# A change to a kernel

A Trainium2 kernel in Tile for eight cores. Each change is traced through the code before it is run; then its result is given, and at the end why.

## The inputs

From the reference program:

~~~python
kernel_name = 'mk_flamingo_gated_d1_seqx_r8_6c934b'
~~~

The reference program's inputs, by name, type and shape, before any split over the cores:

~~~text
x: bfloat16 [16, 128, 256]
ctx_2048: bfloat16 [16, 128, 256]
mask_Bx1x2048_fk1: bfloat16 [16, 1, 256]
g_xattn: bfloat16 [1]
g_ffn: bfloat16 [1]
L0_xattn_Wq: bfloat16 [128, 128]
L0_xattn_bq: bfloat16 [128]
L0_xattn_Wk: bfloat16 [128, 128]
L0_xattn_bk: bfloat16 [128]
L0_xattn_Wv: bfloat16 [128, 128]
L0_xattn_bv: bfloat16 [128]
L0_ffn_W_gate: bfloat16 [16, 256]
L0_ffn_W_qkv: bfloat16 [768, 256]
~~~

## The kernel

This version passes the check below.

~~~python
import math
from concourse import bass, mybir
from concourse.masks import make_identity
F32 = mybir.dt.float32
BF16 = mybir.dt.bfloat16
U32 = mybir.dt.uint32
ALU = mybir.AluOpType
ACTF = mybir.ActivationFunctionType
AX = mybir.AxisListType
ENG = mybir.EngineType
CORES = ("core_a", "core_b", "hbm")
def input_shard_spec():
    return {
        "x": (CORES, None, None),
        "ctx_2048": (CORES, None, None),
        "mask_Bx1x2048_fk1": (CORES, None, None),
    }
def kernel(tc, ins, outs):
    nc = tc.nc
    out = outs[0]
    x, ctx, msk = ins["x"], ins["ctx_2048"], ins["mask_Bx1x2048_fk1"]
    with (
        tc.sbuf_pool(name="const", bufs=1) as cp,
        tc.sbuf_pool(name="work", bufs=2) as wp,
        tc.sbuf_pool(name="probs", bufs=4) as pp,
        tc.psum_pool(name="ps_s", bufs=2) as ps_s,
        tc.psum_pool(name="ps_o", bufs=2) as ps_o,
        tc.psum_pool(name="ps_m", bufs=2) as ps_m,
    ):
        sched = tc.manual_schedule(engines={ENG.PE, ENG.Activation, ENG.DVE, ENG.Pool, ENG.SP})
        sched.__enter__()
        x_sb = cp.tile([128, 2, 256], BF16, name="x_sb")
        c_sb = cp.tile([128, 2, 256], BF16, name="c_sb")
        w3 = cp.tile([128, 3, 128], BF16, name="w3")
        wl = cp.tile([98, 256], BF16, name="wl")
        bvrow = cp.tile([1, 128], BF16, name="bvrow")
        cbf = cp.tile([128, 8], BF16, name="cbf")
        ident = cp.tile([128, 128], BF16, name="ident")
        def col(ap):
            return ap.rearrange("(p a) -> p a", a=1)
        with nc.allow_non_contiguous_dma(reason="columns"):
            nc.sync.dma_start(out=x_sb[:, 0, :], in_=x[0])
            nc.scalar.dma_start(out=w3[:, 1, :], in_=ins["L0_xattn_Wk"][:, :])
            nc.scalar.dma_start(out=c_sb[:, 0, :], in_=ctx[0])
            nc.sync.dma_start(out=w3[:, 0, :], in_=ins["L0_xattn_Wq"][:, :])
            nc.sync.dma_start(out=cbf[:, 0:1], in_=col(ins["L0_xattn_bk"][:]))
            nc.sync.dma_start(out=cbf[:, 1:2], in_=col(ins["L0_xattn_bq"][:]))
            nc.scalar.preload_act_table_set("natural_log_exp_and_others")
            nc.sync.dma_start(out=w3[:, 2, :], in_=ins["L0_xattn_Wv"][:, :])
            nc.sync.dma_start(out=cbf[:, 2:6], in_=msk[:, :, :].rearrange("b a (s p) -> p (b a s)", p=128))
            nc.sync.dma_start(out=bvrow[0:1], in_=ins["L0_xattn_bv"][:].rearrange("(a f) -> a f", a=1))
            nc.sync.dma_start(out=c_sb[:, 1, :], in_=ctx[1])
            nc.sync.dma_start(out=x_sb[:, 1, :], in_=x[1])
            nc.sync.dma_start(out=cbf[:, 6:7], in_=col(ins["g_xattn"][:]).to_broadcast([128, 1]))
            nc.sync.dma_start(out=cbf[:, 7:8], in_=col(ins["g_ffn"][:]).to_broadcast([128, 1]))
            pid = nc.sync.partition_id()
            for a in range(3):
                nc.sync.dma_start(out=wl[32 * a : 32 * a + 32, :],
                                  in_=ins["L0_ffn_W_qkv"][bass.ds(pid * 32 + 256 * a, 32), :])
            nc.sync.dma_start(out=wl[96:98, :], in_=ins["L0_ffn_W_gate"][bass.ds(pid * 2, 2), :])
        make_identity(nc, ident[:])
        pad = cp.tile([128, 128], BF16, name="pad")
        nc.vector.memset(pad[:], 0.0)
        spare = ps_m.tile([128, 128], F32, tag="m", name="spare")
        def warm_up(n):
            for _ in range(n):
                nc.tensor.matmul(spare[:], lhsT=pad[:], rhs=pad[:], start=True, stop=True)
        warm_up(22)
        ones = cp.tile([1, 128], BF16, name="ones")
        nc.vector.memset(ones[:], 1.0)
        eps = cp.tile([128, 1], F32, name="eps")
        nc.vector.memset(eps[:], 1e-5)
        half = cp.tile([128, 1], F32, name="half")
        nc.vector.memset(half[:], -0.5)
        mcol = cp.tile([128, 1], BF16, name="mcol")
        nc.vector.memset(mcol[:], 1.0 / 256)
        def band(name, width, n):
            groups = 128 // (width * n)
            sel = cp.tile([128, n, groups], F32, name=name + "_s")
            nc.gpsimd.memset(sel[:], 1.0)
            for base, cm in ((0, 1), (width - 1, -1)):
                nc.gpsimd.affine_select(
                    out=sel[:], in_=sel[:], compare_op=ALU.is_ge, fill=0.0, base=base,
                    pattern=[[-width * cm, n], [-width * n * cm, groups]], channel_multiplier=cm,
                )
            m = cp.tile([128, n], F32, name=name)
            nc.vector.tensor_reduce(out=m[:], in_=sel[:], axis=AX.X, op=ALU.add)
            return m
        jmask = band("jmask", 8, 4)
        gmask = band("gmask", 32, 4)
        vmask = band("vmask", 16, 2)
        neg = cp.tile([128, 128], BF16, name="neg")
        nc.gpsimd.memset(neg[:], 0.0)
        nc.gpsimd.affine_select(
            out=neg[:], in_=neg[:], compare_op=ALU.is_ge, fill=-1.0e30, base=0,
            pattern=[[1, 128]], channel_multiplier=-1,
        )
        iota16 = cp.tile([128, 16], F32, name="iota16")
        nc.gpsimd.iota(iota16[:], pattern=[[1, 16]], base=0, channel_multiplier=0,
                       allow_small_or_imprecise_dtypes=True)
        vsh = [cp.tile([128, 17], BF16, name=f"vsh{b}") for b in range(2)]
        for b in range(2):
            nc.gpsimd.memset(vsh[b][:], 1.0)
        xn = cp.tile([128, 2, 256], BF16, name="xn")
        qm = cp.tile([128, 4, 2, 256], BF16, name="qm")
        km = cp.tile([128, 4, 2, 256], BF16, name="km")
        vT = cp.tile([128, 2, 2, 16, 9], BF16, name="vT")
        w3T = cp.tile([128, 3, 128], BF16, name="w3T")
        cols = cp.tile([128, 8], F32, name="cols")
        qbias = cp.tile([128, 4], F32, name="qbias")
        kbias = cp.tile([128, 4], F32, name="kbias")
        gt = cp.tile([128, 2], F32, name="gt")
        tmg = cp.tile([128, 4], F32, name="tmg")
        xt_in = cp.tile([128, 2, 2, 128], BF16, name="xt_in")
        def bn(b):
            st = cp.tile([128, 6], F32, name=f"st{b}")
            mv = cp.tile([128, 2], F32, name=f"mv{b}")
            nc.vector.bn_stats(out=st[:], in_=x_sb[:, b, :])
            nc.vector.bn_aggr(out=mv[:], in_=st[:])
            return mv
        def normed(b, mv, rs):
            nc.vector.tensor_scalar(out=xn[:, b, :], in0=x_sb[:, b, :], scalar1=mv[:, 0:1], scalar2=rs[:],
                                    op0=ALU.subtract, op1=ALU.mult)
        mv0 = bn(0)
        ln0 = cp.tile([128, 1], F32, name="ln0")
        rs0 = cp.tile([128, 1], F32, name="rs0")
        nc.scalar.activation(out=ln0[:], in_=mv0[:, 1:2], func=ACTF.Ln, bias=eps[:])
        nc.scalar.activation(out=rs0[:], in_=ln0[:], func=ACTF.Exp, scale=-0.5)
        pw = ps_m.tile([128, 3, 128], BF16, tag="m", name="pw")
        nc.tensor.transpose(pw[:, 1, :], w3[:, 1, :], ident[:])
        nc.vector.tensor_copy(w3T[:, 1, :], pw[:, 1, :])
        nc.tensor.transpose(pw[:, 0, :], w3[:, 0, :], ident[:])
        nc.vector.tensor_copy(w3T[:, 0, :], pw[:, 0, :])
        warm_up(4)
        pk0 = ps_o.tile([128, 256], F32, tag="o", name="pk0")
        nc.tensor.matmul(pk0[:], lhsT=w3T[:, 1, :], rhs=c_sb[:, 0, :], start=True, stop=True)
        warm_up(3)
        normed(0, mv0, rs0)
        nc.vector.tensor_copy(cols[:, 0:2], cbf[:, 0:2])
        nc.vector.tensor_scalar(out=qbias[:], in0=gmask[:], scalar1=cols[:, 1:2], scalar2=None, op0=ALU.mult)
        nc.vector.tensor_scalar(out=kbias[:], in0=jmask[:], scalar1=cols[:, 0:1], scalar2=None, op0=ALU.mult)
        pq0 = ps_o.tile([128, 256], F32, tag="o", name="pq0")
        nc.tensor.matmul(pq0[:], lhsT=w3T[:, 0, :], rhs=xn[:, 0, :], start=True, stop=True)
        def mask_dve(out, ps, bias, mask):
            nc.vector.tensor_scalar(out=out, in0=ps, scalar1=bias, scalar2=mask, op0=ALU.add, op1=ALU.mult)
        mask_dve(km[:, 0, 0, :], pk0[:], cols[:, 0:1], jmask[:, 0:1])
        warm_up(10)
        nc.scalar.activation(out=qm[:, 1, 0, :], in_=pq0[:], func=ACTF.Identity, bias=qbias[:, 1:2], scale=gmask[:, 1:2])
        mask_dve(qm[:, 0, 0, :], pq0[:], cols[:, 1:2], gmask[:, 0:1])
        nc.scalar.activation(out=km[:, 1, 0, :], in_=pk0[:], func=ACTF.Identity, bias=kbias[:, 1:2], scale=jmask[:, 1:2])
        mask_dve(km[:, 2, 0, :], pk0[:], cols[:, 0:1], jmask[:, 2:3])
        mask_dve(km[:, 3, 0, :], pk0[:], cols[:, 0:1], jmask[:, 3:4])
        def late_queries():
            for g in (2, 3):
                mask_dve(qm[:, g, 0, :], pq0[:], cols[:, 1:2], gmask[:, g : g + 1])
        def v_weights():
            nc.tensor.transpose(pw[:, 2, :], w3[:, 2, :], ident[:])
            nc.vector.tensor_copy(w3T[:, 2, :], pw[:, 2, :])
            nc.vector.tensor_copy(cols[:, 2:8], cbf[:, 2:8])
        def v_project(b):
            pv = ps_m.tile([128, 2, 128], F32, tag="m", name="pv")
            for s in range(2):
                nc.tensor.matmul(pv[:, s, :], lhsT=c_sb[:, b, 128 * s : 128 * s + 128], rhs=w3T[:, 2, :],
                                 start=True, stop=False)
                nc.tensor.matmul(pv[:, s, :], lhsT=ones[0:1, 0:128], rhs=bvrow[0:1, :], start=False, stop=True)
            for s in range(2):
                mc = cols[:, 2 + 2 * b + s : 3 + 2 * b + s]
                nc.vector.tensor_scalar(out=vT[:, b, s, :, 0:8], in0=pv[:, s, :].rearrange("p (h d) -> p h d", d=8),
                                        scalar1=mc, scalar2=None, op0=ALU.mult)
                nc.gpsimd.tensor_copy(vT[:, b, s, :, 8], mc.to_broadcast([128, 16]))
        def gates():
            nc.scalar.activation(out=gt[:], in_=cols[:, 6:8], func=ACTF.Exp, scale=2.0)
            nc.vector.tensor_scalar(out=gt[:], in0=gt[:], scalar1=1.0, scalar2=None, op0=ALU.add)
            nc.vector.reciprocal(gt[:], gt[:])
            nc.vector.tensor_scalar(out=gt[:], in0=gt[:], scalar1=-2.0, scalar2=1.0, op0=ALU.mult, op1=ALU.add)
            nc.vector.tensor_scalar(out=tmg[:], in0=cols[:, 2:6], scalar1=gt[:, 0:1], scalar2=None, op0=ALU.mult)
        rs1 = cp.tile([128, 1], F32, name="rs1")
        def norm1():
            mv1 = bn(1)
            ve = cp.tile([128, 1], F32, name="ve")
            nc.vector.tensor_scalar(out=ve[:], in0=mv1[:, 1:2], scalar1=1e-5, scalar2=None, op0=ALU.add)
            nc.gpsimd.tensor_tensor(out=rs1[:], in0=ve[:], in1=half[:], op=ALU.pow)
            return mv1
        q1 = cp.tile([128, 256], BF16, name="q1")
        k1 = cp.tile([128, 256], BF16, name="k1")
        def keys1():
            pk = ps_m.tile([128, 256], F32, tag="m", name="pk1")
            nc.tensor.matmul(pk[:], lhsT=w3T[:, 1, :], rhs=c_sb[:, 1, :], start=True, stop=True)
            nc.vector.tensor_scalar(out=k1[:], in0=pk[:], scalar1=cols[:, 0:1], scalar2=None, op0=ALU.add)
            for j in range(4):
                nc.vector.tensor_scalar(out=km[:, j, 1, :], in0=k1[:], scalar1=jmask[:, j : j + 1], scalar2=None,
                                        op0=ALU.mult)
        def queries1():
            pq = ps_m.tile([128, 256], F32, tag="m", name="pq1")
            nc.tensor.matmul(pq[:], lhsT=w3T[:, 0, :], rhs=xn[:, 1, :], start=True, stop=True)
            nc.vector.tensor_scalar(out=q1[:], in0=pq[:], scalar1=cols[:, 1:2], scalar2=None, op0=ALU.add)
            for g in range(4):
                nc.vector.tensor_scalar(out=qm[:, g, 1, :], in0=q1[:], scalar1=gmask[:, g : g + 1], scalar2=None,
                                        op0=ALU.mult)
        def x_transposes():
            pt = ps_m.tile([128, 2, 2, 128], BF16, tag="m", name="ptx")
            for b in range(2):
                for ct in range(2):
                    nc.tensor.transpose(pt[:, b, ct, :], x_sb[:, b, 128 * ct : 128 * ct + 128], ident[:])
            nc.vector.tensor_copy(xt_in[:], pt[:])
        wpart = cp.tile([128, 2, 98], BF16, name="wpart")
        wall = cp.tile([128, 8, 2, 98], BF16, name="wall")
        ws = cp.tile([98, 1], F32, name="ws")
        wc = cp.tile([98, 256], BF16, name="wc")
        def fw_centre():
            nc.vector.tensor_reduce(out=ws[:], in_=wl[:], axis=AX.X, op=ALU.add)
            nc.vector.tensor_scalar(out=ws[:], in0=ws[:], scalar1=-1.0 / 256, scalar2=None, op0=ALU.mult)
            nc.vector.tensor_scalar(out=wc[:], in0=wl[:], scalar1=ws[:], scalar2=None, op0=ALU.add)
        def fw_transposes():
            pt = ps_m.tile([128, 2, 128], BF16, tag="m", name="pt")
            for ct in range(2):
                nc.tensor.transpose(pt[:, ct, 0:98], wc[:, 128 * ct : 128 * ct + 128], ident[0:98, 0:98])
            nc.vector.tensor_copy(wpart[:], pt[:, :, 0:98])
        def fw_gather():
            with tc.collective(replica_groups=[list(range(8))], shared_outs=[wall[:]], sems=1) as cc:
                (recv,) = cc.sems
                inc = cc.remote_dma_broadcast_einops(wall[:].rearrange("p r t f -> p r (t f)"),
                                                     wpart[:].rearrange("p t f -> p (t f)"),
                                                     remote_sem=recv, repeat="R p f -> S p R f")
                cc.wait_inc(recv, inc, acquire=[wall[:]])
        every = [cp.tile([128, 8, 256], BF16, name=f"every{b}") for b in range(2)]
        mine = [cp.tile([128, 256], BF16, name=f"mine{b}") for b in range(2)]
        class Box:
            pass
        units = []
        for b in range(2):
            for pr in range(2):
                for j in range(4):
                    u = Box()
                    u.b, u.pr, u.j = b, pr, j
                    units.append(u)
        po = {}
        at = [cp.tile([128, 2, 16, 8], BF16, name=f"at{b}") for b in range(2)]
        xT = [cp.tile([128, 2, 128], BF16, name=f"xT{b}") for b in range(2)]
        def scores(u):
            u.sc = ps_s.tile([128, 2, 512], F32, tag="s", name="sc")
            for s in range(2):
                for gi in range(2):
                    g = 2 * u.pr + gi
                    nc.tensor.matmul(u.sc[:, gi, 256 * s : 256 * s + 256], lhsT=km[:, u.j, u.b, 128 * s : 128 * s + 128],
                                     rhs=qm[:, g, u.b, :], start=True, stop=True)
        def expo(u):
            u.p = pp.tile([128, 2, 2, 256], BF16, tag="p", name="p")
            nc.scalar.activation(out=u.p[:].rearrange("p g s t -> p (g s t)"),
                                 in_=u.sc[:].rearrange("p g f -> p (g f)"),
                                 func=ACTF.Exp, scale=1.0 / math.sqrt(8.0))
        def values(u):
            if u.j == 0:
                po[u.b, u.pr] = ps_o.tile([128, 2, 8, 9], F32, tag="o", name="po")
            o = po[u.b, u.pr]
            for gi in range(2):
                hl = 4 * gi + u.j
                for tt in range(2):
                    for s in range(2):
                        nc.tensor.matmul(
                            o[:, tt, hl, :], lhsT=u.p[:, gi, s, 128 * tt : 128 * tt + 128],
                            rhs=vT[:, u.b, s, 8 * u.pr + hl, :], start=(s == 0), stop=(s == 1),
                        )
            if u.j == 3:
                rc = wp.tile([128, 2, 8], F32, tag="rc", name="rc")
                hs = slice(8 * u.pr, 8 * u.pr + 8)
                nc.vector.reciprocal(rc[:], o[:, :, :, 8])
                nc.vector.tensor_tensor(out=rc[:], in0=rc[:],
                                        in1=tmg[:, 2 * u.b : 2 * u.b + 2].unsqueeze(2).to_broadcast([128, 2, 8]), op=ALU.mult)
                nc.vector.tensor_tensor(out=at[u.b][:, :, hs, :], in0=o[:, :, :, 0:8],
                                        in1=rc[:].unsqueeze(3).to_broadcast([128, 2, 8, 8]), op=ALU.mult)
                cs = slice(64 * u.pr, 64 * u.pr + 64)
                nc.vector.tensor_tensor(out=xT[u.b][:, :, cs], in0=at[u.b][:, :, hs, :].rearrange("p t h d -> p t (h d)"),
                                        in1=xt_in[:, u.b, :, cs], op=ALU.add)
        ff = [Box(), Box()]
        def f_square(b):
            f = ff[b]
            f.sq = cp.tile([128, 2, 128], BF16, name=f"sq{b}")
            if b == 1:
                nc.scalar.activation(out=f.sq[:], in_=xT[b][:], func=ACTF.Square)
            else:
                nc.gpsimd.tensor_tensor(out=f.sq[:], in0=xT[b][:], in1=xT[b][:], op=ALU.mult)
        def f_gate(b):
            f = ff[b]
            sq = f.sq
            f.pg = ps_m.tile([128, 18], F32, tag="m", name="pg")
            for ct in range(2):
                nc.tensor.matmul(f.pg[:, 0:16], lhsT=xT[b][:, ct, :], rhs=wall[:, :, ct, 96:98], start=(ct == 0), stop=(ct == 1))
            f.pkv = ps_o.tile([128, 2, 16, 16], F32, tag="o", name="pkv")
            def kv(a):
                for ct in range(2):
                    nc.tensor.matmul(f.pkv[:, a].rearrange("p h d -> p (h d)"), lhsT=xT[b][:, ct, :],
                                     rhs=wall[:, :, ct, 32 + 32 * a : 64 + 32 * a], start=(ct == 0), stop=(ct == 1))
            kv(0)
            for ct in range(2):
                nc.tensor.matmul(f.pg[:, 16:17], lhsT=xT[b][:, ct, :], rhs=mcol[:], start=(ct == 0), stop=(ct == 1))
            for ct in range(2):
                nc.tensor.matmul(f.pg[:, 17:18], lhsT=sq[:, ct, :], rhs=mcol[:], start=(ct == 0), stop=(ct == 1))
            f.pq = ps_m.tile([128, 256], F32, tag="m", name="pqn")
            for ct in range(2):
                nc.tensor.matmul(f.pq[:], lhsT=xT[b][:, ct, :], rhs=wall[:, :, ct, 0:32].rearrange("p (g f) e -> p f g e", f=2), start=(ct == 0), stop=(ct == 1))
            kv(1)
        def f_pick(b):
            f = ff[b]
            m8 = cp.tile([128, 8], F32, name=f"m8{b}")
            nc.vector.max(out=m8[:], in_=f.pg[:, 0:16])
            i8 = cp.tile([128, 8], U32, name=f"i8{b}")
            nc.vector.max_index(out=i8[:], in_max=m8[:], in_values=f.pg[:, 0:16])
            f.ind = cp.tile([128, 16], BF16, name=f"ind{b}")
            nc.vector.tensor_scalar(out=f.ind[:], in0=iota16[:], scalar1=i8[:, 0:1], scalar2=None, op0=ALU.is_equal)
            st = cp.tile([128, 2], F32, name=f"s2{b}")
            nc.vector.tensor_copy(st[:], f.pg[:, 16:18])
            nv = cp.tile([128, 1], F32, name=f"nv{b}")
            nc.vector.scalar_tensor_tensor(out=nv[:], in0=st[:, 0:1], scalar=st[:, 0:1], in1=st[:, 1:2],
                                           op0=ALU.mult, op1=ALU.subtract)
            f.rs = cp.tile([128, 1], F32, name=f"rsf{b}")
            if b == 1:
                ln = cp.tile([128, 1], F32, name=f"lnf{b}")
                nc.scalar.activation(out=ln[:], in_=nv[:], func=ACTF.Ln, bias=eps[:], scale=-1.0)
                nc.scalar.activation(out=f.rs[:], in_=ln[:], func=ACTF.Exp, scale=-0.5)
            else:
                nc.vector.tensor_scalar(out=nv[:], in0=nv[:], scalar1=-1.0, scalar2=1e-5, op0=ALU.mult, op1=ALU.add)
                nc.gpsimd.tensor_tensor(out=f.rs[:], in0=nv[:], in1=half[:], op=ALU.pow)
            qn = cp.tile([128, 256], BF16, name=f"qn{b}")
            f.qn = qn
            if b == 1:
                nc.scalar.copy(qn[:], f.pq[:])
            indb = f.ind[:].unsqueeze(2).to_broadcast([128, 16, 16])
            f.indb = indb
            ksel = cp.tile([128, 16, 16], BF16, name=f"ksel{b}")
            ks = cp.tile([128, 16], BF16, name=f"ks{b}")
            nc.vector.tensor_tensor(out=ksel[:], in0=f.pkv[:, 0], in1=indb, op=ALU.mult)
            with nc.allow_low_precision(reason="one nonzero term"):
                nc.vector.tensor_reduce(out=ks[:], in_=ksel[:].rearrange("p h d -> p d h"), axis=AX.X, op=ALU.add)
            ksr = cp.tile([128, 8, 16], BF16, name=f"ksr{b}")
            nc.vector.tensor_copy(ksr[:], ks[:].unsqueeze(1).to_broadcast([128, 8, 16]))
            f.ksr = ksr
            if b == 0:
                nc.vector.tensor_copy(qn[:], f.pq[:])
            f.dr = cp.tile([128, 128], BF16, name=f"dr{b}")
            nc.vector.tensor_scalar(out=f.dr[:], in0=ident[:], scalar1=f.rs[:], scalar2=None, op0=ALU.mult)
            f.m8 = m8
        def f_keys(b):
            f = ff[b]
            pks = ps_m.tile([128, 128], BF16, tag="m", name="pks")
            nc.tensor.transpose(pks[:], f.ksr[:].rearrange("p r d -> p (r d)"), ident[:])
            f.ksT = cp.tile([128, 128], BF16, name=f"ksT{b}")
            nc.vector.tensor_copy(f.ksT[:], pks[:])
        def f_heads(b):
            f = ff[b]
            pqT = ps_m.tile([128, 2, 128], F32, tag="m", name="pqT")
            for hf in range(2):
                nc.tensor.matmul(pqT[:, hf, :], lhsT=f.qn[:, 128 * hf : 128 * hf + 128], rhs=f.dr[:], start=True, stop=True)
            f.qT = cp.tile([128, 2, 2, 128], BF16, name=f"qT{b}")
            for v in range(2):
                if b == 1 and v == 1:
                    nc.scalar.activation(out=f.qT[:, v], in_=pqT[:], func=ACTF.Copy, scale=vmask[:, v : v + 1])
                else:
                    nc.vector.tensor_scalar(out=f.qT[:, v], in0=pqT[:], scalar1=vmask[:, v : v + 1], scalar2=None,
                                            op0=ALU.mult)
            f.rs4 = cp.tile([128, 1], F32, name=f"rs4{b}")
            nc.vector.tensor_scalar(out=f.rs4[:], in0=f.rs[:], scalar1=0.25, scalar2=None, op0=ALU.mult)
            f.ng = cp.tile([128, 1], F32, name=f"ng{b}")
            nc.vector.tensor_scalar(out=f.ng[:], in0=f.m8[:, 0:1], scalar1=-1.0, scalar2=f.rs[:], op0=ALU.mult, op1=ALU.mult)
        def f_vsel(b):
            f = ff[b]
            vsel = cp.tile([128, 16, 16], F32, name=f"vsel{b}")
            f.vs = cp.tile([128, 16], F32, name=f"vs{b}")
            nc.vector.tensor_tensor(out=vsel[:], in0=f.pkv[:, 1], in1=f.indb, op=ALU.mult)
            nc.vector.tensor_reduce(out=f.vs[:], in_=vsel[:].rearrange("p h d -> p d h"), axis=AX.X, op=ALU.add)
        def f_share(b):
            f = ff[b]
            eg = cp.tile([128, 16], F32, name=f"eg{b}")
            se = cp.tile([128, 1], F32, name=f"se{b}")
            nc.scalar.activation(out=eg[:], in_=f.lg[:], func=ACTF.Exp, bias=f.ng[:], scale=f.rs[:], accum_out=se[:])
            t1 = cp.tile([128, 1], F32, name=f"t1{b}")
            nc.vector.reciprocal(t1[:], se[:])
            nc.vector.tensor_scalar(out=t1[:], in0=t1[:], scalar1=f.rs[:], scalar2=gt[:, 1:2], op0=ALU.mult, op1=ALU.mult)
            nc.vector.tensor_scalar(out=vsh[b][:, 0:16], in0=f.vs[:], scalar1=t1[:], scalar2=None, op0=ALU.mult)
        def f_save(b):
            f = ff[b]
            f.lg = cp.tile([128, 16], F32, name=f"lgs{b}")
            nc.vector.tensor_copy(f.lg[:], f.pg[:, 0:16])
        def f_residual(b):
            f = ff[b]
            px = ps_m.tile([128, 256], F32, tag="m", name="px")
            for tt in range(2):
                nc.tensor.matmul(px[:, 128 * tt : 128 * tt + 128], lhsT=at[b][:, tt].rearrange("p h d -> p (h d)"),
                                 rhs=ident[:], start=True, stop=True)
            f.x1 = cp.tile([128, 256], F32, name=f"x1{b}")
            nc.vector.tensor_tensor(out=f.x1[:], in0=px[:], in1=x_sb[:, b, :], op=ALU.add)
        def f_scores(b, u):
            f = ff[b]
            f.sc = ps_s.tile([128, 2, 512], F32, tag="s", name="sf")
            for gi in range(2):
                nc.tensor.matmul(f.sc[:, gi, :], lhsT=ident[:],
                                 rhs=neg[:].unsqueeze(1).to_broadcast([128, 4, 128]), start=True, stop=True)
            for v in range(2):
                for gi in range(2):
                    g = 2 * u + gi
                    nc.tensor.matmul(f.sc[:, gi, 256 * v : 256 * v + 256],
                                     lhsT=f.ksT[32 * g : 32 * g + 32, :],
                                     rhs=f.qT[32 * g : 32 * g + 32, v].rearrange("p a q -> p (a q)"),
                                     start=False, stop=True, skip_group_check=True)
            return f.sc
        def f_exp(b, sc):
            f = ff[b]
            p = pp.tile([128, 2, 2, 2, 128], BF16, tag="p", name="pf")
            nc.scalar.activation(out=p[:].rearrange("p g v a q -> p (g v a q)"),
                                 in_=sc[:].rearrange("p g f -> p (g f)"), func=ACTF.Exp, scale=f.rs4[:])
            return p
        def f_values(b, u, p):
            f = ff[b]
            py = ps_o.tile([128, 8, 17], F32, tag="o", name="py")
            for gi in range(2):
                for hf in range(2):
                    for v in range(2):
                        hl = 4 * gi + 2 * hf + v
                        nc.tensor.matmul(py[:, hl, :], lhsT=p[:, gi, v, hf, :], rhs=vsh[b][:], start=True, stop=True)
            ry = wp.tile([128, 8], F32, tag="ry", name="ry")
            nc.vector.reciprocal(ry[:], py[:, :, 16])
            y = wp.tile([128, 8, 16], F32, tag="y", name="y")
            nc.vector.tensor_tensor(out=y[:], in0=py[:, :, 0:16], in1=ry[:].unsqueeze(2).to_broadcast([128, 8, 16]),
                                    op=ALU.mult)
            cs = slice(128 * u, 128 * u + 128)
            nc.vector.tensor_tensor(out=mine[b][:, cs], in0=f.x1[:, cs], in1=y[:].rearrange("p h d -> p (h d)"), op=ALU.add)
        def gather(b):
            with tc.collective(replica_groups=[list(range(8))], shared_outs=[every[b][:]], sems=1) as cc:
                (recv,) = cc.sems
                inc = cc.remote_dma_broadcast_einops(every[b][:], mine[b][:], remote_sem=recv, repeat="R p f -> S p R f")
                cc.wait_inc(recv, inc, acquire=[every[b][:]])
            nc.sync.dma_start(out=out[:, :, :].rearrange("(r k) p f -> k p r f", k=2)[b], in_=every[b][:])
        box = Box()
        def do_norm1():
            box.mv1 = norm1()
        after = {
            0: [v_weights, late_queries, do_norm1],
            1: [lambda: v_project(0)],
            2: [lambda: normed(1, box.mv1, rs1), x_transposes],
            3: [keys1, gates],
            4: [queries1, fw_centre],
            5: [fw_transposes, fw_gather],
            6: [lambda: v_project(1)],
            8: [lambda: f_square(0)],
            9: [lambda: f_gate(0)],
            10: [lambda: f_save(0), lambda: f_pick(0)],
            11: [lambda: f_keys(0), lambda: f_vsel(0)],
            12: [lambda: f_heads(0)],
            13: [lambda: f_residual(0)],
        }
        n, done = len(units), 0
        scores(units[0])
        for i in range(n):
            if i + 1 < n:
                scores(units[i + 1])
            expo(units[i])
            while done < i - (1 if i > 5 else 2) + 1:
                values(units[done])
                done += 1
            for fn in after.get(i, ()):
                fn()
        s00 = f_scores(0, 0)
        p00 = f_exp(0, s00)
        values(units[n - 1])
        f_square(1)
        f_gate(1)
        s01 = f_scores(0, 1)
        f_share(0)
        f_save(1)
        f_pick(1)
        f_keys(1)
        f_heads(1)
        p01 = f_exp(0, s01)
        s10 = f_scores(1, 0)
        p10 = f_exp(1, s10)
        s11 = f_scores(1, 1)
        f_vsel(1)
        f_share(1)
        f_values(0, 0, p00)
        f_values(0, 1, p01)
        p11 = f_exp(1, s11)
        f_residual(1)
        f_values(1, 0, p10)
        f_values(1, 1, p11)
        sched.__exit__(None, None, None)
        gather(0)
        gather(1)
~~~

## The check

Each version is built for the chip and then run in the instruction-level simulator with its race detector on. The run must end, and the outputs must be finite and agree with the reference within bounds. A version can fail by a data race, a semaphore race, a deadlock, NaN or inf, wrong values, a read of memory that it has not written, or a refusal by the build. The simulator fills memory that was never written with NaN and refuses most reads of bytes that still belong to an earlier tile. Tile gives a tile its slot at its first write; tiles of one tag take their slots in the order in which the code first writes them, while other ready work may be reordered; a deadlock over slots is found when the kernel is built.

## Change 1, to the kernel above

~~~diff
--- before.py
+++ after.py
@@ -437,16 +437,17 @@
             0: [v_weights, late_queries, do_norm1],
             1: [lambda: v_project(0)],
             2: [lambda: normed(1, box.mv1, rs1), x_transposes],
-            3: [keys1, gates],
+            3: [keys1],
             4: [queries1, fw_centre],
-            5: [fw_transposes, fw_gather],
-            6: [lambda: v_project(1)],
+            5: [gates],
+            6: [fw_transposes, fw_gather],
+            7: [lambda: v_project(1)],
             8: [lambda: f_square(0)],
             9: [lambda: f_gate(0)],
             10: [lambda: f_save(0), lambda: f_pick(0)],
             11: [lambda: f_keys(0), lambda: f_vsel(0)],
-            12: [lambda: f_heads(0)],
-            13: [lambda: f_residual(0)],
+            13: [lambda: f_heads(0)],
+            14: [lambda: f_residual(0)],
         }
         n, done = len(units), 0
         scores(units[0])
@@ -459,9 +460,9 @@
                 done += 1
             for fn in after.get(i, ()):
                 fn()
+        values(units[n - 1])
         s00 = f_scores(0, 0)
         p00 = f_exp(0, s00)
-        values(units[n - 1])
         f_square(1)
         f_gate(1)
         s01 = f_scores(0, 1)
~~~

### Trace

1. The diff, hunk by hunk.
 - `3:` loses `gates`. It touches `cols`, `gt`, `tmg` (SBUF, pool `const`).
 - `5:` now holds `gates`; `fw_transposes, fw_gather` go to `6:`. They touch `wc`, `wpart`, `wall`, tag `m`, and the collective's `recv`.
 - `v_project(1)` goes from `6:` to `7:`. It touches tag `m` and `vT[:, 1]`.
 - `f_heads(0)` goes from 12 to 13 and `f_residual(0)` from 13 to 14. They touch tag `m`, `f.qT`, `f.rs4`, `f.ng`, `f.x1`.
 - `values(units[n - 1])` moves ahead of `f_scores(0, 0)` and `f_exp(0, s00)`. It touches tags `o`, `s`, `p`, `rc`.

2. The loop by hand. The bound is `done < i - (1 if i > 5 else 2) + 1`, so for i up to 5 it is `done < i - 1`.
 - i=0 and 1: no `values`.
 - i=2: unit 0. i=3: unit 1. i=4: unit 2. i=5: `done < 4`, so unit 3.
 - i=6: `done < 6`, so units 4 and 5. i=7: unit 6. i=8: unit 7. From there unit i-1, so i=15 gives unit 14.
 - The `after.get(i, ())` functions run after the `values` calls of the same trip.

3. Does `gates` still precede every reader of its outputs? Its last line writes `tmg`: `nc.vector.tensor_scalar(out=tmg[:], in0=cols[:, 2:6], scalar1=gt[:, 0:1]...)`. The reader is in `values` under `if u.j == 3`: `in1=tmg[:, 2 * u.b : 2 * u.b + 2].unsqueeze(2)...`. Units run over b, pr, j, so units 3, 7, 11 and 15 have j=3. Unit 3 (b=0, pr=0) has its `values` in trip i=5.

4. Does any other line fill `tmg` earlier? `tmg = cp.tile([128, 4], F32, name="tmg")` only declares it; no memset or DMA names it. In the old order `gates` ran at the end of trip 3, two trips before unit 3's read. Now trip 5 issues `values(units[3])` first, with its DVE `tensor_tensor` reading `tmg[:, 0:2]`, and `gates` only afterwards.

5. Could scheduling turn the order round? Both instructions run on DVE, whose queue the Trainium skill calls strict FIFO, and the read is traced before the write. Dependencies follow traced order, so the pair is a write-after-read: the write waits for the read. No traced producer exists for unit 3's read. `tmg` has not even had the first write that would give it a slot. The read meets bytes nobody wrote, on every schedule.

6. Does `gt` suffer likewise? `gt[:, 1:2]` is read in `f_share`, after the loop, and `cols[:, 6:8]` is filled in `v_weights` at trip 0. Those reads are in order; only `tmg` is early.

7. `fw_gather` at 6 against its reader: `wall` is first read in `f_gate(0)` at 9. `wc` comes from trip 4 and `wpart` from `fw_transposes` just before. The `cc.wait_inc(recv, inc, acquire=[wall[:]])` still precedes the matmuls, so this is in order.

8. `v_project(1)` at 7: `vT[:, 1]` is first read by unit 8, whose `values` runs at i=9. Two trips of margin remain.

9. `f_heads(0)` at 13 needs `f.qn`, `f.dr`, `f.rs` and `f.m8` from 10, all written. `f.ksT` and `f.qT` are first needed by `f_scores(0, 0)` after the loop. Tag `m` (2 bufs) takes `pks` at 11, `pqT` at 13, `px` at 14; each is drained by copies in its own function. No cycle appears.

10. `values(units[15])` ahead of `f_scores(0, 0)`: `u.p` was written by `expo(units[15])` in trip 15, and `po[1, 1]` was opened by unit 12 at i=13. Tag `s`: `sf` reuses a slot that `expo` has already read. Tag `p` has 4 bufs; units 12 to 15 are consumed before `p00`. It closes, and `xT[1]` is complete before `f_square(1)`.

11. Weighing: the rest of the reordering holds. Unit 3's read of `tmg` in trip 5 precedes its only writer, `gates`, on every schedule. The forecast is a read of never-written memory; NaN spreading into `at` would be only a consequence of it.

Verdict before the run: it reads memory that it has not written, or goes out of bounds (chance of passing: 3 in 100).

### Result

The version read memory that it had not written, or went out of bounds.

~~~text
concourse.bass_interp.WorkerFailure: Worker process crashed during simulation: 1 (exit code 1), 2 (exit code 1), 3 (exit code 1), 4 (exit code 1), 5 (exit code 1), 6 (exit code 1), 7 (exit code 1), 8 (exit code 1)
Worker 1 raised RuntimeError: Attempt to read data for sbuf tensor tmg_216 (id: 37) accessed memory that's uninitialized
(The other workers' errors are in this exception's `raised`, and on stderr.)
~~~

## Trying a fix

Steps 3 to 5 found this fault: `tmg_216` is the `tmg` tile that `values(units[3])` reads in trip 5, before `gates` of that trip writes it. The error is from worker 1, and all eight workers exited. A repair must run `gates` by the end of trip 4, still one trip later than originally.

~~~diff
--- before.py
+++ after.py
@@ -439,6 +439,5 @@
             2: [lambda: normed(1, box.mv1, rs1), x_transposes],
             3: [keys1],
-            4: [queries1, fw_centre],
-            5: [gates],
+            4: [queries1, fw_centre, gates],
             6: [fw_transposes, fw_gather],
             7: [lambda: v_project(1)],
~~~

At the end of trip 4 `gates` finds `cols[:, 2:8]` filled in trip 0, and its last DVE line precedes the `tmg` read of unit 3 in trip 5. It uses no PSUM slot and adds no instruction. The moved `fw_gather`, `v_project(1)`, `f_heads(0)` and last `values` have not yet been shown to work by a run, but each producer and slot release still comes first in the code. A hidden second fault is the small remaining risk. Chance of passing: 94 in 100.

The patched version passed the check.

The run confirms that running `gates` at the end of trip 4 cures the read, with no added order; it was not run on a chip. It gives up one of the two trips by which the change delayed `gates`. "A repair must run `gates` by the end of trip 4" is too strict: a call in trip 5 ahead of its `values` calls would also write `tmg` first. The other moves ran only together with it.

## Why change 1 failed

The deciding rule is the code's own trace order, together with the stated check on unwritten memory: within a trip the `values` calls come before the `after` functions. The kernel before the change was protected because it ran `gates` at the end of trip 3.

The output on a chip would be wrong too: the code puts the multiply before any write of `tmg`, so batch 0's first eight heads would be scaled by leftover bytes (not run).

The trace in hindsight. The forecast was right, and steps 2 to 5 decided it. Unit 8's `values` at i=9 and unit 15's after the loop also hold. A detail of step 1 is false: it lists tag `s` for `values(units[n - 1])`, which touches the tags `o`, `p` and `rc`; tag `s` is allocated only in `scores` and `f_scores`. Step 9's "drained by copies" fits only `pks`: `pqT` is read by multiplies with `vmask` and `px` by an add, each still in its own function. The forecast rests on neither detail. The patched version, which keeps the moves of steps 7 to 10, passed the check and showed no fault in them, though no run tested one of them alone.

To carry over. When a helper is moved to a later trip of a software-pipelined loop, work out in which trip each reader of its outputs first runs, and whether that reader is issued before or after the helper inside the same trip.
